# A change to a kernel

A Trainium2 kernel in Tile for eight cores. Each change is traced through the code before it is run; then its result is given, and at the end why.

## The inputs

From the reference program:

~~~python
kernel_name = 'mk_conv_preact_d1_conv_nchw64_8447ec'
_drawn_inputs = setup_float32
def setup_float32(seed: int = 0):
    np.random.seed(seed)
    _w = jnp.asarray
    def _rec_inputs():
        import jax
        import jax.numpy as jnp
        _gk = jax.random.key(0)
        x = -0.0009438 + 1 * jax.random.normal(jax.random.fold_in(_gk, 1), (2, 64, 96, 96), jnp.float32)
        return x
    x = _rec_inputs()
    def _L0_conv_setup():
        import jax, jax.numpy as jnp
        import numpy as np
        C = 64
        def conv1x1(x, w, b):
            return jnp.einsum('bchw,oc->bohw', x, w) + b[None, :, None, None]
        key = jax.random.key(0)
        ks = jax.random.split(key, 7)
        B, H, W = (2, 96, 96)
        s = 1.0 / np.sqrt(C)
        return {'frame': jax.random.normal(ks[0], (B, C, H, W), dtype=jnp.float32), 'theta_w': jax.random.uniform(ks[1], (C, C), jnp.float32, -s, s), 'theta_b': jax.random.uniform(ks[2], (C,), jnp.float32, -s, s), 'phi_w': jax.random.uniform(ks[3], (C, C), jnp.float32, -s, s), 'phi_b': jax.random.uniform(ks[4], (C,), jnp.float32, -s, s), 'W_w': jax.random.uniform(ks[5], (C, C), jnp.float32, -s, s), 'W_b': jax.random.uniform(ks[6], (C,), jnp.float32, -s, s)}
    _L0_conv_all = _L0_conv_setup()
    _L0_conv_in = {k: v for k, v in _L0_conv_all.items() if k in ('theta_w', 'theta_b', 'phi_w', 'phi_b', 'W_w', 'W_b', )}
    del _L0_conv_all
    return {
        "x": x,
        "L0_conv_theta_w": _L0_conv_in["theta_w"],
        "L0_conv_theta_b": _L0_conv_in["theta_b"],
        "L0_conv_phi_w": _L0_conv_in["phi_w"],
        "L0_conv_phi_b": _L0_conv_in["phi_b"],
        "L0_conv_W_w": _L0_conv_in["W_w"],
        "L0_conv_W_b": _L0_conv_in["W_b"],
    }
def setup_float32(seed=0):
    import zlib
    import numpy as np
    out = dict(_drawn_inputs(seed))
    spreads = {}
    factors = {}
    for name, (base, spread) in spreads.items():
        noise = np.random.default_rng([zlib.crc32(name.encode()), seed]).standard_normal(out[name].shape)
        drawn = base * np.exp(spread * noise) if base else spread * noise
        out[name] = jnp.asarray(drawn.astype(out[name].dtype))
    for name, factor in factors.items():
        out[name] = (out[name] * factor).astype(out[name].dtype)
    return out
def setup_inputs():
    return {k: jnp.asarray(v).astype(jnp.bfloat16) for k, v in setup_float32(0).items()}
~~~

## The kernel

This version passes the check below.

~~~python
from concourse import bass, mybir
from concourse.libnrt import (
    PhysicalAddress,
    get_dma_mask_from_physical,
    logical_to_physical_core_id,
)
FP32 = mybir.dt.float32
BF16 = mybir.dt.bfloat16
I32 = mybir.dt.int32
ACT = mybir.ActivationFunctionType
ALU = mybir.AluOpType
AX = mybir.AxisListType
PE = mybir.EngineType.PE
ACTE = mybir.EngineType.Activation
DVE = mybir.EngineType.DVE
POOL = mybir.EngineType.Pool
SP = mybir.EngineType.SP
NB = 2
C = 64
N = 9216
HN = N // 2
NQ = N // 8
HQ = NQ // 2
STAGES = [(0, 4 * k, 4) for k in range(9)] + [(1, 4 * k, 4) for k in range(3)] + [
    (1, 12 + 2 * k, 2) for k in range(11)] + [(1, 34, 1), (1, 35, 1)]
EPS = 1e-5
LIMIT = 1e30
NE = 6
PIECES = [[(0, 0, 512, 0, 0, 0), (0, 512, 512, 1, 0, 1), (0, 1024, 128, 2, 0, 0), (1, 0, 128, 2, 128, 0)],
          [(1, 128, 512, 0, 0, 1), (1, 640, 512, 1, 0, 0)]]
SPAN = [(0, 1280), (1280, 2304)]
def input_shard_spec():
    return {}
def kernel(tc, ins, outs):
    nc = tc.nc
    x = ins["x"]
    tw, tb = ins["L0_conv_theta_w"], ins["L0_conv_theta_b"]
    pw, pb = ins["L0_conv_phi_w"], ins["L0_conv_phi_b"]
    ww, wb = ins["L0_conv_W_w"], ins["L0_conv_W_b"]
    out = outs[0]
    xf = x.rearrange("b c h w -> b c (h w)")
    of = out.rearrange("b c h w -> b c (h w)")
    groups8 = [list(range(8))]
    with tc.sbuf_pool(name="const", bufs=1) as cp, \
         tc.sbuf_pool(name="small", bufs=3) as sp, \
         tc.sbuf_pool(name="ebuf", bufs=1) as ep, \
         tc.psum_pool(name="ps", bufs=1) as pp:
        def ctile(shape, dt, name):
            return cp.tile(shape, dt, name=name)
        xq = [ctile([128, HQ], BF16, f"xq{b}") for b in range(NB)]
        xd = [ctile([128, NQ], BF16, f"xd{b}") for b in range(NB)]
        xr = [ctile([128, HN], BF16, f"xr{b}") for b in range(NB)]
        wts = ctile([C, 3, C], BF16, "wts")
        bia = ctile([C, 2], BF16, "bia")
        wbb = ctile([128, 1], BF16, "wbb")
        def load_q(b):
            nc.sync.dma_start(out=xq[b][:],
                              in_=xf[b, :, bass.ds(no[0], NQ)].rearrange("c (h f) -> h c f", h=2))
        def load_d(b):
            for h in range(2):
                nc.sync.dma_start(out=xd[b][h * C:(h + 1) * C, :], in_=xf[b, :, bass.ds(no[0], NQ)])
        def load_r(b, lo, hi):
            nc.sync.dma_start(out=xr[b][:, lo:hi], in_=xf[b].rearrange("c (h f) -> h c f", h=2)[:, :, lo:hi])
        ri = ctile([128, 128], I32, "ri")
        ci = ctile([128, 128], I32, "ci")
        rj = ctile([128, 128], I32, "rj")
        cj = ctile([128, 128], I32, "cj")
        eq = ctile([128, 128], FP32, "eq")
        gmat = ctile([128, 128], BF16, "gmat")
        cmat = ctile([128, 128], BF16, "cmat")
        bmask = ctile([128, 128], FP32, "bmask")
        idd = ctile([C, 2, C], BF16, "idd")
        ident = ctile([128, 128], BF16, "ident")
        half = ctile([128, 1], FP32, "half")
        ceps = ctile([128, 3], FP32, "ceps")
        tbb = ctile([128, 128], BF16, "tbb")
        wT4 = ctile([128, 4, C], BF16, "wT4")
        SB = [pp.tile([128, 3, 512], FP32, name="SA"), pp.tile([128, 2, 512], FP32, name="SB")]
        ZB = [pp.tile([128, 512], FP32, name=f"Z{p}") for p in range(2)]
        Z = [z[:, 0:HQ // 2] for z in ZB]
        U = pp.tile([128, 512], FP32, name="U")
        V = U
        d_ = [dict() for _ in range(NB)]
        def stats_local(b):
            st = ctile([128, 2, 6], FP32, f"st{b}")
            for k in range(2):
                nc.vector.bn_stats(out=st[:, k, :], in_=xq[b][:, k * (HQ // 2):(k + 1) * (HQ // 2)])
            al = ctile([128, 8, 12], FP32, f"stall{b}")
            with tc.collective(replica_groups=groups8, shared_outs=[al[:]], sems=1) as cc:
                inc = cc.remote_dma_broadcast_einops(al[:], st[:].rearrange("p a b -> p (a b)"),
                                                     remote_sem=cc.sems[0], repeat="R p f -> S p R f")
                cc.wait_inc(cc.sems[0], inc, acquire=[al[:]])
            d_[b]["stall"] = al
        def stats_a(b):
            d = d_[b]
            mv = ctile([128, 2], FP32, f"mv{b}")
            hl = ctile([128, 2, 2], BF16, f"hl{b}")
            nc.vector.bn_aggr(out=mv[:], in_=d["stall"][:].rearrange("p a b -> p (a b)"))
            nc.vector.scalar_tensor_tensor(out=mv[:, 1:2], in0=mv[:, 0:1], scalar=mv[:, 0:1],
                                           in1=mv[:, 1:2], op0=ALU.mult, op1=ALU.add)
            nc.vector.tensor_copy(out=hl[:, 0, :], in_=mv[:])
            nc.vector.tensor_sub(hl[:, 1, :], mv[:], hl[:, 0, :])
            d["hl"] = hl
        def stats_b(b, ps):
            hl = d_[b]["hl"]
            for k in range(2):
                nc.tensor.matmul(ps[:, 0:2], lhsT=gmat[:], rhs=hl[:, k, :], start=(k == 0), stop=(k == 1))
            for k in range(2):
                nc.tensor.matmul(ps[:, 2:3], lhsT=cmat[:], rhs=hl[:, k, 0:1], start=(k == 0), stop=(k == 1))
        def stats_c(b, ps):
            gs = ctile([128, 3], FP32, f"gs{b}")
            nc.vector.tensor_tensor(out=gs[:], in0=ps[:, 0:3], in1=ceps[:], op=ALU.add)
            var = ctile([128, 1], FP32, f"var{b}")
            nc.vector.scalar_tensor_tensor(out=var[:], in0=gs[:, 0:1], scalar=gs[:, 0:1], in1=gs[:, 1:2],
                                           op0=ALU.mult, op1=ALU.subtract)
            nc.vector.tensor_scalar(out=var[:], in0=var[:], scalar1=-EPS, scalar2=-1.0, op0=ALU.min, op1=ALU.mult)
            rstd = ctile([128, 1], FP32, f"rstd{b}")
            nc.gpsimd.tensor_tensor(out=rstd[:], in0=var[:], in1=half[:], op=ALU.pow)
            d_[b].update(gs=gs, rstd=rstd, xc=ctile([128, NQ], BF16, f"xc{b}"),
                         u=ctile([128, 2, HN], BF16, f"u{b}"))
        def norm_m(b, lo, hi, eng):
            sl = xr[b][:, lo:hi]
            eng.tensor_scalar(out=sl, in0=sl, scalar1=d_[b]["gs"][:, 0:1], scalar2=d_[b]["rstd"][:],
                              op0=ALU.subtract, op1=ALU.mult)
        def norm_n(b, lo, hi, eng):
            eng.tensor_scalar(out=d_[b]["xc"][:, lo:hi], in0=xd[b][:, lo:hi], scalar1=d_[b]["gs"][:, 2:3],
                              scalar2=d_[b]["rstd"][:], op0=ALU.subtract, op1=ALU.mult)
        def u_both(b, lo, hi, ps):
            d = d_[b]
            w = hi - lo
            for k in range(2):
                nc.tensor.matmul(ps[:, k * w:(k + 1) * w], lhsT=mt0[:, k, :], rhs=xr[b][:, lo:hi],
                                 start=True, stop=True)
            nc.vector.tensor_scalar(out=d["u"][:, :, lo:hi], in0=ps[:, 0:2 * w].rearrange("p (k w) -> p k w", k=2),
                                    scalar1=cst[:], scalar2=None, op0=ALU.add)
        def u_mm(G, ps):
            b, k = divmod(G, 9)
            nc.tensor.matmul(ps[:], lhsT=mt0[:, 0, :], rhs=xr[b][:, k * 512:(k + 1) * 512], start=True, stop=True)
        def u_out(G, ps):
            b, k = divmod(G, 9)
            u = d_[b]["u"]
            sl = slice(k * 512, (k + 1) * 512)
            nc.vector.tensor_scalar(out=u[:, 0, sl], in0=ps[:], scalar1=cst[:], scalar2=None, op0=ALU.add)
            for h in range(2):
                nc.sync.dma_start(out=u[(1 - h) * C:(2 - h) * C, 1, sl], in_=u[h * C:(h + 1) * C, 0, sl])
        def v_mm(g, lo, dst):
            b, j0, nb = STAGES[g]
            n = min(2, nb)
            nc.tensor.matmul(dst[:, lo * 128:(lo + n) * 128], lhsT=tbb[:],
                             rhs=wT4[:, 0:2 * n, :].rearrange("p a b -> p (a b)"), start=True, stop=False)
            for j in range(lo, lo + n):
                m = (j0 + j) * 128
                nc.tensor.matmul(dst[:, j * 128:(j + 1) * 128], lhsT=xr[b][:, m:m + 128], rhs=pt0[:],
                                 start=False, stop=(j == lo + n - 1))
        free = list(range(NE))
        ebuf = {}
        sums = {}
        land = {}
        trees = {}
        vts = {}
        unread = [ctile([128, NQ], BF16, f"unread{k}") for k in range(3)]
        alltot = ctile([128, 2 * N // 128], FP32, "alltot")
        def quad(b, T):
            return ebuf[b, T // 4][1]
        def scores(g, t, again):
            b, j0, nb = STAGES[g]
            d = d_[b]
            T = 2 * j0 + t
            if T % 4 == 0:
                jb = free.pop(0)
                ebuf[b, T // 4] = (jb, ep.tile([128, 4, NQ], BF16, name=f"e{jb}"))
            acc = g == len(STAGES) - 1
            if t == 0:
                sums[g] = sp.tile([128, 4 if acc else 2 * nb], FP32, name="sumsz" if acc else f"sums{nb}")
                if acc:
                    nc.gpsimd.memset(sums[g][:, 1:2], 0.0)
            ef = quad(b, T)[:].rearrange("p a b -> p (a b)")
            off = (T % 4) // 2 * 2 * NQ
            col = (T // 2) * 128
            sb = SB[t % 2]
            lo, hi = SPAN[t % 2]
            for h, c0, w, bank, bc, r in PIECES[t % 2][0:2] * again + PIECES[t % 2]:
                nc.tensor.matmul(sb[:, bank, bc:bc + w],
                                 lhsT=d["u"][r * C:(r + 1) * C, int(r != h), col:col + 128],
                                 rhs=d["xc"][r * C:(r + 1) * C, c0:c0 + w], start=True, stop=True)
            kw = dict(accum_out=sums[g][:, 2:3]) if acc and t == 1 else {}
            nc.scalar.activation(out=ef[:, off + lo:off + hi],
                                 in_=sb[:].rearrange("p a b -> p (a b)")[:, 0:hi - lo], func=ACT.Exp, **kw)
        def total_of(src, dst):
            w = src.shape[-1]
            buf = unread.pop(0)
            unread.append(buf)
            nc.vector.tensor_scalar(out=buf[:, 0:w], in0=src, scalar1=1.0, scalar2=0.0, op0=ALU.mult, op1=ALU.add,
                                    accum_out=dst)
        def sum_tile(g, t, w=NQ, col=None):
            b, j0, _ = STAGES[g]
            T = 2 * j0 + t
            col = t if col is None else col
            total_of(quad(b, T)[:, T % 4, 0:w], sums[g][:, col:col + 1])
        def halve(g, t):
            b, j0, _ = STAGES[g]
            T = 2 * j0 + t
            w = NQ // 2
            tp = sp.tile([128, w], BF16, name="halves", bufs=3)
            e = quad(b, T)
            nc.gpsimd.tensor_tensor(out=tp[:], in0=e[:, T % 4, 0:w], in1=e[:, T % 4, w:2 * w], op=ALU.add)
            trees[g, t] = tp
        def sum_halves(g, t):
            total_of(trees[g, t][:], sums[g][:, t:t + 1])
        def gather_sums(g):
            w = sums[g].shape[1]
            L = ctile([128, 8, w], FP32, f"land{g}")
            with tc.collective(replica_groups=groups8, shared_outs=[L[:]], sems=1) as cc:
                inc = cc.remote_dma_broadcast_einops(L[:], sums[g][:], remote_sem=cc.sems[0],
                                                     repeat="R p f -> S p R f")
                cc.wait_inc(cc.sems[0], inc, acquire=[L[:]])
            land[g] = L
        def norm_steps(g, src):
            st = {}
            w = 2 * STAGES[g][2]
            first = sum(2 * st_[2] for st_ in STAGES[:g])
            def total():
                st["tot"] = alltot[:, first:first + w]
                if land[g].shape[2] == w:
                    nc.vector.reduce_sum(out=st["tot"], in_=land[g][:].rearrange("p r t -> p t r"), axis=AX.X)
                else:
                    nc.vector.reduce_sum(out=st["tot"], in_=land[g][:].rearrange("p r (t k) -> p t r k", k=2),
                                         axis=AX.XY)
            def recip():
                st["rec"] = sp.tile([128, w], FP32, name=f"rec{w}")
                nc.vector.reciprocal(out=st["rec"][:], in_=st["tot"])
            def scale():
                vts[g] = sp.tile([128, w, C], BF16, name=f"vt{w}")
                nc.vector.tensor_tensor(out=vts[g][:], in0=src[:, 0:w * C].rearrange("p (t c) -> p t c", t=w),
                                        in1=st["rec"][:].unsqueeze(2).to_broadcast([128, w, C]), op=ALU.mult)
            return [total, recip, scale]
        def av(g, t, p):
            b, j0, _ = STAGES[g]
            T = 2 * j0 + t
            e = quad(b, T)
            w = HQ // 2
            for h in range(2):
                lo = h * HQ + p * w
                nc.tensor.matmul(ZB[p][h * C:(h + 1) * C, 0:w], lhsT=vts[g][:, t, :], rhs=e[:, T % 4, lo:lo + w],
                                 start=False, stop=(T == N // 128 - 1))
            if T % 4 == 3 and p == 1:
                free.append(ebuf[b, T // 4][0])
        mine = [[ctile([128, HQ // 2], BF16, f"mine{b}{p}") for p in range(2)] for b in range(NB)]
        every = [ctile([128, 8, HQ // 2], BF16, f"every{k}") for k in range(4)]
        def residual(b, p):
            w = HQ // 2
            nc.tensor.matmul(Z[p], lhsT=ident[:], rhs=xq[b][:, p * w:(p + 1) * w], start=True, stop=False)
        def evac(b, p, act=False):
            if act:
                nc.scalar.activation(out=mine[b][p][:], in_=Z[p], func=ACT.Identity, bias=wbd[:])
            else:
                nc.vector.tensor_scalar(out=mine[b][p][:], in0=Z[p], scalar1=wbd[:], scalar2=None, op0=ALU.add)
        def deliver(b):
            w = HQ // 2
            pieces = [(p, h) for p in range(2) for h in range(2)]
            with tc.collective(replica_groups=groups8, shared_outs=[e[:] for e in every], sems=4,
                               alternate_barrier_sems=True) as cc:
                for arm in tc.SwitchCoreId([POOL, SP], n=256):
                    rank = arm.logical % 8
                    phys = [logical_to_physical_core_id(arm.logical - rank + r, arm.node_id_4, trn_type="TRN2")
                            for r in range(8)]
                    root = PhysicalAddress.from_phys(phys[0], node_id=arm.node_id_4)
                    for k, (p, h) in enumerate(pieces):
                        rows = slice(h * C, (h + 1) * C)
                        cc.remote_dma(every[k][rows, rank, :], mine[b][p][rows, :], remote_sem=cc.sems[k],
                                      pid=root.pnc, routing_id=root.rid,
                                      dma_engine_mask=get_dma_mask_from_physical(arm.pa.phys, phys[0]))
                    if rank:
                        continue
                    due = sum(bin(get_dma_mask_from_physical(q, phys[0])).count("1") for q in phys)
                    for k, (p, h) in enumerate(pieces):
                        rows = slice(h * C, (h + 1) * C)
                        cc.wait_inc(cc.sems[k], due, acquire=[every[k][rows]])
                    for k, (p, h) in enumerate(pieces):
                        nc.sync.dma_start(
                            out=of[b].rearrange("c (r h f) -> h c r f", r=8, h=2)[h, :, :, p * w:(p + 1) * w],
                            in_=every[k][h * C:(h + 1) * C])
        junk = ctile([128, 512], BF16, "junk")
        def warm(n):
            for _ in range(n):
                nc.tensor.matmul(ZB[1][:], lhsT=junk[:, 0:128], rhs=junk[:], start=True, stop=True)
        pid = nc.sync.partition_id()
        no = [nc.sync.snap(pid * NQ + h * HQ) for h in range(2)]
        with tc.manual_schedule(engines={PE, ACTE, DVE, POOL, SP}):
            nc.gpsimd.iota(ri[:], [[0, 128]], base=0, channel_multiplier=1)
            nc.gpsimd.iota(ci[:], [[1, 128]], base=0, channel_multiplier=0)
            nc.scalar.preload_act_table(ACT.Exp)
            load_q(0)
            nc.gpsimd.dma_start(out=wts[:, 0, :], in_=tw[:, :])
            nc.gpsimd.dma_start(out=wts[:, 1, :], in_=pw[:, :])
            nc.gpsimd.dma_start(out=bia[:, 1:2], in_=pb[:].rearrange("(c o) -> c o", o=1))
            load_r(0, 0, 512)
            load_d(0)
            load_q(1)
            load_r(0, 512, 2560)
            load_r(0, 2560, HN)
            load_d(1)
            nc.sync.dma_start(out=wts[:, 2, :], in_=ww[:, :])
            nc.sync.dma_start(out=bia[:, 0:1], in_=tb[:].rearrange("(c o) -> c o", o=1))
            for h in range(2):
                nc.sync.dma_start(out=wbb[h * C:(h + 1) * C, :], in_=wb[:].rearrange("(c o) -> c o", o=1))
            nc.vector.memset(junk[:], 0.0)
            nc.vector.memset(half[:], -0.5)
            nc.vector.memset(ceps[:], 0.0)
            nc.vector.memset(ceps[:, 1:2], EPS)
            nc.vector.memset(tbb[:], 0.0)
            nc.vector.memset(wT4[:], 0.0)
            nc.vector.tensor_scalar(out=rj[:], in0=ri[:], scalar1=63, scalar2=None, op0=ALU.bitwise_and)
            nc.vector.tensor_scalar(out=cj[:], in0=ci[:], scalar1=63, scalar2=None, op0=ALU.bitwise_and)
            nc.vector.tensor_tensor(out=eq[:], in0=rj[:], in1=cj[:], op=ALU.is_equal)
            nc.vector.tensor_scalar(out=cmat[:], in0=eq[:], scalar1=0.5, scalar2=None, op0=ALU.mult)
            nc.vector.tensor_scalar(out=rj[:], in0=rj[:], scalar1=1, scalar2=None, op0=ALU.logical_shift_right)
            nc.vector.tensor_scalar(out=cj[:], in0=cj[:], scalar1=1, scalar2=None, op0=ALU.logical_shift_right)
            nc.vector.tensor_tensor(out=eq[:], in0=rj[:], in1=cj[:], op=ALU.is_equal)
            nc.vector.tensor_scalar(out=gmat[:], in0=eq[:], scalar1=0.25, scalar2=None, op0=ALU.mult)
            nc.vector.tensor_scalar(out=rj[:], in0=ri[:], scalar1=64, scalar2=None, op0=ALU.bitwise_and)
            nc.vector.tensor_scalar(out=cj[:], in0=ci[:], scalar1=64, scalar2=None, op0=ALU.bitwise_and)
            nc.vector.tensor_tensor(out=bmask[:], in0=rj[:], in1=cj[:], op=ALU.is_equal)
            nc.vector.tensor_tensor(out=idd[:, 0, :], in0=ri[0:C, 0:C], in1=ci[0:C, 0:C], op=ALU.is_equal)
            nc.vector.tensor_copy(out=idd[:, 1, :], in_=idd[:, 0, :])
            mt0 = ctile([128, 2, 128], BF16, "mt0")
            pt0 = ctile([128, 128], BF16, "pt0")
            wtd = ctile([C, 2, 2, C], BF16, "wtd")
            cst = ctile([128, 1], FP32, "cst")
            wbd = ctile([128, 1], FP32, "wbd")
            nc.vector.tensor_copy(out=wtd[:, 0], in_=wts[:, 0, :].unsqueeze(1).to_broadcast([C, 2, C]))
            nc.vector.tensor_copy(out=wtd[:, 1], in_=wts[:, 1, :].unsqueeze(1).to_broadcast([C, 2, C]))
            thd = wtd[:, 0].rearrange("p a b -> p (a b)")
            phd = wtd[:, 1].rearrange("p a b -> p (a b)")
            warm(7)
            nc.tensor.matmul(U[:, 0:128], lhsT=phd, rhs=thd, start=True, stop=True)
            nc.tensor.matmul(U[:, 128:129], lhsT=thd, rhs=bia[:, 1:2], start=True, stop=True)
            stats_local(0)
            nc.vector.tensor_tensor(out=mt0[:, 0, :], in0=U[:, 0:128], in1=bmask[:], op=ALU.mult)
            nc.vector.tensor_tensor(out=mt0[:, 1, :], in0=U[:, 0:128], in1=mt0[:, 0, :], op=ALU.subtract)
            nc.vector.tensor_copy(out=cst[:], in_=U[:, 128:129])
            stats_a(0)
            warm(5)
            stats_b(0, ZB[0])
            warm(4)
            stats_c(0, ZB[0])
            norm_m(0, 0, 128, nc.vector)
            norm_n(0, 0, NQ, nc.vector)
            u_both(0, 0, 128, ZB[0])
            warm(1)
            def setup(slot):
                if slot == 0:
                    norm_m(0, 128, 512, nc.vector)
                elif slot == 1:
                    u_both(0, 128, 320, U)
                    u_both(0, 320, 512, ZB[0])
                    norm_m(0, 512, 1024, nc.vector)
                elif slot == 3:
                    u_mm(1, U)
                    u_out(1, U)
                    nc.vector.tensor_tensor(out=ident[:], in0=ri[:], in1=ci[:], op=ALU.is_equal)
                    norm_m(0, 1024, 1536, nc.vector)
                elif slot == 4:
                    nc.tensor.matmul(ZB[0][0:C, 0:128], lhsT=wts[:, 2, :], rhs=idd[:].rearrange("p a b -> p (a b)"),
                                     start=True, stop=True)
                    nc.vector.tensor_copy(
                        out=wT4[0:C].rearrange("p (a b) c -> p a (b c)", a=2),
                        in_=ZB[0][0:C, 0:128].unsqueeze(1).to_broadcast([C, 2, 128]))
                    nc.vector.tensor_copy(out=tbb[0:C, :], in_=bia[:, 0:1].to_broadcast([C, 128]))
                elif slot == 5:
                    u_mm(2, U)
                    u_out(2, U)
                    nc.vector.tensor_copy(out=wbd[:], in_=wbb[:])
                    norm_m(0, 1536, 2048, nc.vector)
                elif slot == 6:
                    nc.tensor.matmul(ZB[0][:, 0:128], lhsT=thd, rhs=wT4[0:C, 0:2, :].rearrange("p a b -> p (a b)"),
                                     start=True, stop=True)
                    nc.vector.tensor_tensor(out=pt0[:], in0=ZB[0][:, 0:128], in1=bmask[:], op=ALU.mult)
                elif slot == 10:
                    stats_local(1)
                elif slot == 20:
                    stats_a(1)
                elif slot in (21, 25, 29):
                    load_r(1, (slot - 21) // 4 * 1536, (slot - 17) // 4 * 1536)
                elif slot == 24:
                    stats_b(1, U)
                    stats_c(1, U)
                if slot % 8 == 0 and 1 <= slot // 8 <= 5:
                    k = slot // 8 + 3
                    norm_m(0, k * 512, (k + 1) * 512, nc.gpsimd)
                if slot in (33, 41):
                    norm_n(1, (slot - 33) // 8 * HQ, (slot - 25) // 8 * HQ, nc.gpsimd)
                if slot >= 48 and slot % 8 < 2:
                    k = 2 * (slot // 8 - 6) + slot % 8
                    if k < 9:
                        norm_m(1, k * 512, (k + 1) * 512, nc.gpsimd)
                if 0 < slot < 13:
                    warm(1)
            plan = {}
            def at(when, fn, *a):
                plan.setdefault(when, []).append(lambda: fn(*a))
            def interleave(when, first, second):
                for k in range(max(len(first), len(second))):
                    for lst in (first, second):
                        if k < len(lst):
                            at(when, lst[k])
            bases = []
            n = 0
            for _, _, nb in STAGES:
                bases.append(n)
                n += 2 * nb
            TOTAL = n
            last = len(STAGES) - 1
            for G, w in zip(range(3, 18), (14, 22, 30, 38, 46, 54, 62, 64, 70, 72, 78, 80, 86, 88, 94)):
                at(w, u_mm, G, U)
                at(w + 0.2, u_out, G, U)
            gx, gy, gz = last - 2, last - 1, last
            for g, (b, _, nb) in enumerate(STAGES):
                nt = 2 * nb
                base, end = bases[g], bases[g] + nt
                for t in range(nt if g < gz else 0):
                    if t == nt - 3:
                        at(base + t + 0.9, halve, g, t)
                        at(base + t + 1.92, sum_halves, g, t)
                    else:
                        at(base + t + 0.9, sum_tile, g, t)
                if g == gz:
                    at(base + 0.12, sum_tile, g, 0)
                    at(base + 0.14, sum_tile, g, 1, 128, 3)
                at(end - 0.06, gather_sums, g)
                if g < gx:
                    for lo in range(0, nb, 2):
                        at(end + 2, v_mm, g, lo, V)
                    for f in norm_steps(g, V):
                        at(end + 2.3, f)
            us = {gx: U[:, 0:256], gy: U[:, 256:384], gz: U[:, 384:512]}
            for g in us:
                at(bases[gz], v_mm, g, 0, us[g])
            for f, w in zip(norm_steps(gx, us[gx]), (0.10, 0.11, 0.13)):
                at(bases[gz] + w, f)
            for g, w in ((gy, TOTAL), (gz, TOTAL + 1)):
                for f in norm_steps(g, us[g]):
                    at(w, f)
            for g, n in ((gx, 4), (gy, 2)):
                for t in range(n):
                    for p in range(2):
                        at(TOTAL - 0.5 if g == gx else TOTAL, av, g, t, p)
            for p in range(2):
                for t in range(2):
                    at(TOTAL + 2, av, gz, t, p)
                at(TOTAL + 2, evac, NB - 1, p, p == 1)
            at(TOTAL + 3, deliver, NB - 1)
            queue = []
            for g in range(gx):
                nt = 2 * STAGES[g][2]
                ready = bases[g] + nt + 5
                if STAGES[g][0] == 1:
                    ready = max(ready, 87)
                queue += [(ready, g, t) for t in range(nt)]
            w = 13
            while queue:
                k = 0
                while queue and k < (3 if 93 < w < 103 else 2) and queue[0][0] <= w:
                    _, g, t = queue.pop(0)
                    for p in range(2):
                        if t == 0 and g in (0, 9):
                            at(w, residual, STAGES[g][0], p)
                        at(min(w, TOTAL - 0.6), av, g, t, p)
                    k += 1
                    if t == 7 and g == 8:
                        for p in range(2):
                            at(w + 0.1, evac, 0, p)
                        at(w + 1, deliver, 0)
                w += 2
            def run(lim):
                for w in sorted(k for k in plan if k <= lim):
                    for f in plan.pop(w):
                        f()
            slot = 0
            for g, (b, j0, nb) in enumerate(STAGES):
                for t in range(2 * nb):
                    scores(g, t, int(84 <= slot < 87))
                    setup(slot)
                    run(slot + 0.5)
                    slot += 1
            run(10 ** 6)
            inr = sp.tile([128, 2 * N // 128], FP32, name="inr", bufs=1)
            inr1 = sp.tile([128, 1], FP32, name="inr1", bufs=1)
            inrb = sp.tile([128, 1], BF16, name="inrb", bufs=1)
            ones = sp.tile([128, 1], BF16, name="ones", bufs=1)
            redo = sp.tile([1, 1], I32, name="redo", bufs=1)
            nc.vector.memset(ones[:], 1.0)
            nc.vector.tensor_scalar(out=inr[:], in0=alltot[:], scalar1=LIMIT, scalar2=None, op0=ALU.is_lt)
            nc.vector.tensor_reduce(out=inr1[:], in_=inr[:], axis=AX.X, op=ALU.min)
            nc.vector.tensor_copy(out=inrb[:], in_=inr1[:])
            nc.tensor.matmul(U[0:1, 0:1], lhsT=inrb[:], rhs=ones[:], start=True, stop=True)
            nc.vector.tensor_scalar(out=redo[:], in0=U[0:1, 0:1], scalar1=127.5, scalar2=None, op0=ALU.is_lt)
        again = nc.values_load(redo[0:1, 0:1], skip_runtime_bounds_check_because="only compared with zero")
        with tc.If(again > 0):
            zsum = ctile([128, HN], FP32, "zsum")
            ub = ctile([128, 2, 128], BF16, "ub")
            xb = ctile([128, 128], BF16, "xb")
            mx = ctile([128, 6], FP32, "mx")
            sm = ctile([128, 6], FP32, "sm")
            nmx = ctile([128, 1], FP32, "nmx")
            tt = ctile([128, 1], FP32, "tt")
            rr = ctile([128, 1], FP32, "rr")
            vf = ctile([128, C], BF16, "vf")
            ef = [ep.tile([128, HN], BF16, name=f"e{k}") for k in range(3)]
            SA = SB[0]
            def raw(b, h, i):
                for j in range(3):
                    r, blk = divmod(3 * i + j, 9)
                    nc.tensor.matmul(SA[:, j, :], lhsT=ub[r * C:(r + 1) * C, int(r != h), :],
                                     rhs=xr[b][r * C:(r + 1) * C, blk * 512:(blk + 1) * 512], start=True, stop=True)
            for b in range(NB):
                nc.vector.memset(zsum[:], 0.0)
                with tc.For_i(0, HN, 128) as m:
                    nc.vector.tensor_copy(out=ub[:], in_=d_[b]["u"][:, :, bass.ds(m, 128)])
                    nc.vector.tensor_copy(out=xb[:], in_=xr[b][:, bass.ds(m, 128)])
                    for h in range(2):
                        for i in range(6):
                            raw(b, h, i)
                            nc.vector.reduce_max(out=mx[:, i:i + 1], in_=SA[:].rearrange("p a b -> p (a b)"), axis=AX.X)
                        nc.vector.reduce_max(out=nmx[:], in_=mx[:], axis=AX.X)
                        nc.vector.tensor_scalar(out=nmx[:], in0=nmx[:], scalar1=-1.0, scalar2=None, op0=ALU.mult)
                        for i in range(6):
                            raw(b, h, i)
                            r, off = divmod(3 * i, 9)
                            nc.scalar.activation(out=ef[r][:, off * 512:(off + 3) * 512],
                                                 in_=SA[:].rearrange("p a b -> p (a b)"), func=ACT.Exp,
                                                 bias=nmx[:], accum_out=sm[:, i:i + 1])
                        nc.vector.reduce_sum(out=tt[:], in_=sm[:], axis=AX.X)
                        nc.vector.reciprocal(out=rr[:], in_=tt[:])
                        nc.tensor.matmul(U[:, 0:C], lhsT=tbb[:], rhs=wT4[:, 0, :], start=True, stop=False)
                        nc.tensor.matmul(U[:, 0:C], lhsT=xb[:], rhs=pt0[:, h * C:(h + 1) * C], start=False, stop=True)
                        nc.vector.tensor_scalar(out=vf[:], in0=U[:, 0:C], scalar1=rr[:], scalar2=None, op0=ALU.mult)
                        for blk in range(9):
                            zt = ZB[blk % 2]
                            sl = slice(blk * 512, (blk + 1) * 512)
                            for r in range(2):
                                nc.tensor.matmul(zt[r * C:(r + 1) * C, :], lhsT=vf[:], rhs=ef[r][:, sl],
                                                 start=True, stop=True)
                            nc.vector.tensor_tensor(out=zsum[:, sl], in0=zt[:], in1=zsum[:, sl], op=ALU.add)
                for h in range(2):
                    nc.sync.dma_start(out=ef[0][h * C:(h + 1) * C, :], in_=xf[b, :, h * HN:(h + 1) * HN])
                nc.vector.scalar_tensor_tensor(out=ef[2][:], in0=zsum[:], scalar=wbd[:], in1=ef[0][:],
                                               op0=ALU.add, op1=ALU.add)
                for h in range(2):
                    nc.sync.dma_start(out=of[b, :, h * HN:(h + 1) * HN], in_=ef[2][h * C:(h + 1) * C, :])
~~~

## The check

Each version is built for the chip and then run in the instruction-level simulator with its race detector on. The run must end, and the outputs must be finite and agree with the reference within bounds. A version can fail by a data race, a semaphore race, a deadlock, NaN or inf, wrong values, a read of memory that it has not written, or a refusal by the build. The simulator fills memory that was never written with NaN and refuses most reads of bytes that still belong to an earlier tile. Tile gives a tile its slot at its first write; tiles of one tag take their slots in the order in which the code first writes them, while other ready work may be reordered; a deadlock over slots is found when the kernel is built.

## Change 1, to the kernel above

~~~diff
--- before.py
+++ after.py
@@ -22,7 +22,7 @@
 NQ = N // 8
 HQ = NQ // 2
 STAGES = [(0, 4 * k, 4) for k in range(9)] + [(1, 4 * k, 4) for k in range(3)] + [
-    (1, 12 + 2 * k, 2) for k in range(11)] + [(1, 34, 1), (1, 35, 1)]
+    (1, 12 + 2 * k, 2) for k in range(10)] + [(1, k, 1) for k in range(32, 36)]
 EPS = 1e-5
 LIMIT = 1e30
 NE = 6
@@ -53,12 +53,12 @@
         wts = ctile([C, 3, C], BF16, "wts")
         bia = ctile([C, 2], BF16, "bia")
         wbb = ctile([128, 1], BF16, "wbb")
-        def load_q(b):
+        def load_q(b, rank):
             nc.sync.dma_start(out=xq[b][:],
-                              in_=xf[b, :, bass.ds(no[0], NQ)].rearrange("c (h f) -> h c f", h=2))
-        def load_d(b):
+                              in_=xf[b, :, rank * NQ:(rank + 1) * NQ].rearrange("c (h f) -> h c f", h=2))
+        def load_d(b, rank):
             for h in range(2):
-                nc.sync.dma_start(out=xd[b][h * C:(h + 1) * C, :], in_=xf[b, :, bass.ds(no[0], NQ)])
+                nc.sync.dma_start(out=xd[b][h * C:(h + 1) * C, :], in_=xf[b, :, rank * NQ:(rank + 1) * NQ])
         def load_r(b, lo, hi):
             nc.sync.dma_start(out=xr[b][:, lo:hi], in_=xf[b].rearrange("c (h f) -> h c f", h=2)[:, :, lo:hi])
         ri = ctile([128, 128], I32, "ri")
@@ -72,7 +72,8 @@
         idd = ctile([C, 2, C], BF16, "idd")
         ident = ctile([128, 128], BF16, "ident")
         half = ctile([128, 1], FP32, "half")
-        ceps = ctile([128, 3], FP32, "ceps")
+        eps = ctile([128, 1], FP32, "eps")
+        epshl = ctile([128, 2, 2], BF16, "epshl")
         tbb = ctile([128, 128], BF16, "tbb")
         wT4 = ctile([128, 4, C], BF16, "wT4")
         SB = [pp.tile([128, 3, 512], FP32, name="SA"), pp.tile([128, 2, 512], FP32, name="SB")]
@@ -103,16 +104,16 @@
             d["hl"] = hl
         def stats_b(b, ps):
             hl = d_[b]["hl"]
-            for k in range(2):
-                nc.tensor.matmul(ps[:, 0:2], lhsT=gmat[:], rhs=hl[:, k, :], start=(k == 0), stop=(k == 1))
+            for k, r in enumerate((epshl[:, 0, :], epshl[:, 1, :], hl[:, 0, :], hl[:, 1, :])):
+                nc.tensor.matmul(ps[:, 0:2], lhsT=gmat[:], rhs=r, start=(k == 0), stop=(k == 3))
             for k in range(2):
                 nc.tensor.matmul(ps[:, 2:3], lhsT=cmat[:], rhs=hl[:, k, 0:1], start=(k == 0), stop=(k == 1))
         def stats_c(b, ps):
             gs = ctile([128, 3], FP32, f"gs{b}")
-            nc.vector.tensor_tensor(out=gs[:], in0=ps[:, 0:3], in1=ceps[:], op=ALU.add)
             var = ctile([128, 1], FP32, f"var{b}")
-            nc.vector.scalar_tensor_tensor(out=var[:], in0=gs[:, 0:1], scalar=gs[:, 0:1], in1=gs[:, 1:2],
-                                           op0=ALU.mult, op1=ALU.subtract)
+            nc.vector.tensor_scalar(out=var[:], in0=ps[:, 0:1], scalar1=ps[:, 0:1], scalar2=ps[:, 1:2],
+                                    op0=ALU.mult, op1=ALU.subtract)
+            nc.vector.tensor_copy(out=gs[:], in_=ps[:, 0:3])
             nc.vector.tensor_scalar(out=var[:], in0=var[:], scalar1=-EPS, scalar2=-1.0, op0=ALU.min, op1=ALU.mult)
             rstd = ctile([128, 1], FP32, f"rstd{b}")
             nc.gpsimd.tensor_tensor(out=rstd[:], in0=var[:], in1=half[:], op=ALU.pow)
@@ -171,7 +172,7 @@
                 ebuf[b, T // 4] = (jb, ep.tile([128, 4, NQ], BF16, name=f"e{jb}"))
             acc = g == len(STAGES) - 1
             if t == 0:
-                sums[g] = sp.tile([128, 4 if acc else 2 * nb], FP32, name="sumsz" if acc else f"sums{nb}")
+                sums[g] = sp.tile([128, 4 if acc else 2 * nb], FP32, bufs=3, name="sumsz" if acc else f"sums{nb}")
                 if acc:
                     nc.gpsimd.memset(sums[g][:, 1:2], 0.0)
             ef = quad(b, T)[:].rearrange("p a b -> p (a b)")
@@ -250,11 +251,14 @@
         def residual(b, p):
             w = HQ // 2
             nc.tensor.matmul(Z[p], lhsT=ident[:], rhs=xq[b][:, p * w:(p + 1) * w], start=True, stop=False)
-        def evac(b, p, act=False):
-            if act:
-                nc.scalar.activation(out=mine[b][p][:], in_=Z[p], func=ACT.Identity, bias=wbd[:])
+        def evac(b, p, part=None):
+            w = HQ // 2
+            lo, hi = (0, w) if part is None else (part * w // 2, (part + 1) * w // 2)
+            if part == 1:
+                nc.scalar.activation(out=mine[b][p][:, lo:hi], in_=Z[p][:, lo:hi], func=ACT.Identity, bias=wbd[:])
             else:
-                nc.vector.tensor_scalar(out=mine[b][p][:], in0=Z[p], scalar1=wbd[:], scalar2=None, op0=ALU.add)
+                nc.vector.tensor_scalar(out=mine[b][p][:, lo:hi], in0=Z[p][:, lo:hi], scalar1=wbd[:], scalar2=None,
+                                        op0=ALU.add)
         def deliver(b):
             w = HQ // 2
             pieces = [(p, h) for p in range(2) for h in range(2)]
@@ -284,30 +288,31 @@
         def warm(n):
             for _ in range(n):
                 nc.tensor.matmul(ZB[1][:], lhsT=junk[:, 0:128], rhs=junk[:], start=True, stop=True)
-        pid = nc.sync.partition_id()
-        no = [nc.sync.snap(pid * NQ + h * HQ) for h in range(2)]
         with tc.manual_schedule(engines={PE, ACTE, DVE, POOL, SP}):
             nc.gpsimd.iota(ri[:], [[0, 128]], base=0, channel_multiplier=1)
             nc.gpsimd.iota(ci[:], [[1, 128]], base=0, channel_multiplier=0)
             nc.scalar.preload_act_table(ACT.Exp)
-            load_q(0)
+            for arm in tc.SwitchCoreId([SP], n=128):
+                rank = arm.logical % 8
+                load_q(0, rank)
+                load_r(0, 0, 512)
+                load_d(0, rank)
+                load_q(1, rank)
+                load_d(1, rank)
             nc.gpsimd.dma_start(out=wts[:, 0, :], in_=tw[:, :])
             nc.gpsimd.dma_start(out=wts[:, 1, :], in_=pw[:, :])
             nc.gpsimd.dma_start(out=bia[:, 1:2], in_=pb[:].rearrange("(c o) -> c o", o=1))
-            load_r(0, 0, 512)
-            load_d(0)
-            load_q(1)
             load_r(0, 512, 2560)
             load_r(0, 2560, HN)
-            load_d(1)
             nc.sync.dma_start(out=wts[:, 2, :], in_=ww[:, :])
             nc.sync.dma_start(out=bia[:, 0:1], in_=tb[:].rearrange("(c o) -> c o", o=1))
             for h in range(2):
                 nc.sync.dma_start(out=wbb[h * C:(h + 1) * C, :], in_=wb[:].rearrange("(c o) -> c o", o=1))
             nc.vector.memset(junk[:], 0.0)
             nc.vector.memset(half[:], -0.5)
-            nc.vector.memset(ceps[:], 0.0)
-            nc.vector.memset(ceps[:, 1:2], EPS)
+            nc.vector.memset(epshl[:], 0.0)
+            nc.vector.memset(eps[:], EPS)
+            nc.vector.tensor_copy(out=epshl[:, 0, 1:2], in_=eps[:])
             nc.vector.memset(tbb[:], 0.0)
             nc.vector.memset(wT4[:], 0.0)
             nc.vector.tensor_scalar(out=rj[:], in0=ri[:], scalar1=63, scalar2=None, op0=ALU.bitwise_and)
@@ -321,6 +326,7 @@
             nc.vector.tensor_scalar(out=rj[:], in0=ri[:], scalar1=64, scalar2=None, op0=ALU.bitwise_and)
             nc.vector.tensor_scalar(out=cj[:], in0=ci[:], scalar1=64, scalar2=None, op0=ALU.bitwise_and)
             nc.vector.tensor_tensor(out=bmask[:], in0=rj[:], in1=cj[:], op=ALU.is_equal)
+            nc.vector.tensor_sub(epshl[:, 1, 1:2], eps[:], epshl[:, 0, 1:2])
             nc.vector.tensor_tensor(out=idd[:, 0, :], in0=ri[0:C, 0:C], in1=ci[0:C, 0:C], op=ALU.is_equal)
             nc.vector.tensor_copy(out=idd[:, 1, :], in_=idd[:, 0, :])
             mt0 = ctile([128, 2, 128], BF16, "mt0")
@@ -328,6 +334,7 @@
             wtd = ctile([C, 2, 2, C], BF16, "wtd")
             cst = ctile([128, 1], FP32, "cst")
             wbd = ctile([128, 1], FP32, "wbd")
+            stats_local(0)
             nc.vector.tensor_copy(out=wtd[:, 0], in_=wts[:, 0, :].unsqueeze(1).to_broadcast([C, 2, C]))
             nc.vector.tensor_copy(out=wtd[:, 1], in_=wts[:, 1, :].unsqueeze(1).to_broadcast([C, 2, C]))
             thd = wtd[:, 0].rearrange("p a b -> p (a b)")
@@ -335,7 +342,6 @@
             warm(7)
             nc.tensor.matmul(U[:, 0:128], lhsT=phd, rhs=thd, start=True, stop=True)
             nc.tensor.matmul(U[:, 128:129], lhsT=thd, rhs=bia[:, 1:2], start=True, stop=True)
-            stats_local(0)
             nc.vector.tensor_tensor(out=mt0[:, 0, :], in0=U[:, 0:128], in1=bmask[:], op=ALU.mult)
             nc.vector.tensor_tensor(out=mt0[:, 1, :], in0=U[:, 0:128], in1=mt0[:, 0, :], op=ALU.subtract)
             nc.vector.tensor_copy(out=cst[:], in_=U[:, 128:129])
@@ -414,12 +420,12 @@
             for G, w in zip(range(3, 18), (14, 22, 30, 38, 46, 54, 62, 64, 70, 72, 78, 80, 86, 88, 94)):
                 at(w, u_mm, G, U)
                 at(w + 0.2, u_out, G, U)
-            gx, gy, gz = last - 2, last - 1, last
+            gw, gx, gy, gz = range(last - 3, last + 1)
             for g, (b, _, nb) in enumerate(STAGES):
                 nt = 2 * nb
                 base, end = bases[g], bases[g] + nt
                 for t in range(nt if g < gz else 0):
-                    if t == nt - 3:
+                    if nt > 2 and t == nt - 3:
                         at(base + t + 0.9, halve, g, t)
                         at(base + t + 1.92, sum_halves, g, t)
                     else:
@@ -428,44 +434,47 @@
                     at(base + 0.12, sum_tile, g, 0)
                     at(base + 0.14, sum_tile, g, 1, 128, 3)
                 at(end - 0.06, gather_sums, g)
-                if g < gx:
+                if g < gw:
                     for lo in range(0, nb, 2):
                         at(end + 2, v_mm, g, lo, V)
                     for f in norm_steps(g, V):
                         at(end + 2.3, f)
-            us = {gx: U[:, 0:256], gy: U[:, 256:384], gz: U[:, 384:512]}
-            for g in us:
-                at(bases[gz], v_mm, g, 0, us[g])
+            us = {gw: U[:, 256:384], gx: U[:, 384:512], gy: U[:, 0:128], gz: U[:, 128:256]}
+            for g, w in ((gw, bases[gx]), (gx, bases[gx]), (gy, bases[gz]), (gz, bases[gz])):
+                at(w, v_mm, g, 0, us[g])
+            for f in norm_steps(gw, us[gw]):
+                at(bases[gy] - 0.04, f)
             for f, w in zip(norm_steps(gx, us[gx]), (0.10, 0.11, 0.13)):
                 at(bases[gz] + w, f)
             for g, w in ((gy, TOTAL), (gz, TOTAL + 1)):
                 for f in norm_steps(g, us[g]):
                     at(w, f)
-            for g, n in ((gx, 4), (gy, 2)):
-                for t in range(n):
+            for g, w in ((gw, bases[gz] + 0.4), (gx, TOTAL - 0.5), (gy, TOTAL)):
+                for t in range(2):
                     for p in range(2):
-                        at(TOTAL - 0.5 if g == gx else TOTAL, av, g, t, p)
+                        at(w, av, g, t, p)
             for p in range(2):
                 for t in range(2):
                     at(TOTAL + 2, av, gz, t, p)
-                at(TOTAL + 2, evac, NB - 1, p, p == 1)
+                for act in range(2):
+                    at(TOTAL + 2, evac, NB - 1, p, act)
             at(TOTAL + 3, deliver, NB - 1)
             queue = []
-            for g in range(gx):
+            for g in range(gw):
                 nt = 2 * STAGES[g][2]
-                ready = bases[g] + nt + 5
+                ready = bases[g] + nt + (7 if g == 0 else 5)
                 if STAGES[g][0] == 1:
                     ready = max(ready, 87)
                 queue += [(ready, g, t) for t in range(nt)]
             w = 13
             while queue:
                 k = 0
-                while queue and k < (3 if 93 < w < 103 else 2) and queue[0][0] <= w:
+                while queue and k < (3 if w in (27, 43, 59, 75) or 93 < w < 103 else 2) and queue[0][0] <= w:
                     _, g, t = queue.pop(0)
                     for p in range(2):
                         if t == 0 and g in (0, 9):
                             at(w, residual, STAGES[g][0], p)
-                        at(min(w, TOTAL - 0.6), av, g, t, p)
+                        at(min(w, bases[gz] + 0.3), av, g, t, p)
                     k += 1
                     if t == 7 and g == 8:
                         for p in range(2):
@@ -479,7 +488,7 @@
             slot = 0
             for g, (b, j0, nb) in enumerate(STAGES):
                 for t in range(2 * nb):
-                    scores(g, t, int(84 <= slot < 87))
+                    scores(g, t, int(slot == 85))
                     setup(slot)
                     run(slot + 0.5)
                     slot += 1
~~~

### Trace

1. Diff, in order.
 - `STAGES`: ten nb=2 stages from j0=12, then nb=1 at 32..35. This affects `sums1`, `vt2`, `rec2`, `land*`, `alltot`.
 - `load_q/load_d`: static rank slices of `xf` into `xq`, `xd`.
 - `ceps` becomes `eps` [128,1] FP32 and `epshl` [128,2,2] BF16.
 - `stats_b`: four matmuls into `ps[:,0:2]`. `stats_c`: a `tensor_scalar` with PSUM scalars, then a copy to `gs`.
 - `sums` gets an explicit `bufs=3`.
 - `evac` by column halves on two engines.
 - `pid`/`no` removed; a `SwitchCoreId([SP], n=128)` holds seven DMAs.
 - `stats_local(0)` earlier.
 - Tail: `gw`, new `us` columns of bank U, new `av` times, queue limits, `again` only at slot 85.

2. STAGES. Blocks of batch 1: 0..11, then 12+2k for k=0..9 ends at 30,31, then 32..35: all 36. Slots: 72+24+40+8=144, so `TOTAL`=144. Bases: g9=72, g12=96, g21=132, gw(22)=136, gx=138, gy=140, gz(25)=142. `alltot` widths add up to 144 = 2·9216/128.

3. Loads. Does anything still use `no`? Only `load_q` and `load_d` did, and both now take `rank`. Slice rank·1152..+1152 with rank = `arm.logical % 8` ends at 9216 for rank 7, in bounds. Each arm writes `xq0`, `xr0[0:512]`, both halves of `xd0`, `xq1`, `xd1`: the same tiles in every arm. Remaining `load_r(0,512,2560)` and `(2560,HN)` complete `xr[0]`. All consumers come later in program order. The body of `SwitchCoreId` is unprinted; `deliver` puts SP DMAs into arms too, with n=256, but how n=128 is counted is not shown. Seven DMAs against 128 leaves no visible fault. That remains a small unknown.

4. Epsilon. `memset(epshl)`, `memset(eps)`, copy into `epshl[:,0,1:2]`, and later `tensor_sub` into `epshl[:,1,1:2]`: all bytes are written before `stats_b(0)`. `gmat` has 0.25 on rows with equal `(p&63)>>1`: four rows out of 128, so the eps columns sum to bf16(eps)+remainder in column 1 and 0 in column 0. Flags: start at k=0, stop at k=3, all on the same two columns, then the `cmat` group starts. Its start clears bits of the bank, not data, as the Trainium skill's PSUM page states, and the first group is finished. Values hold.

5. `stats_c`. `in0=ps[:,0:1]`, scalars `ps[:,0:1]` and `ps[:,1:2]`: is a second PSUM tensor read as zeros? The PSUM page limits VectorE to one PSUM tensor input but says pointer scalars do not count; both are FP32, as the shared scalar dtype requires, and start on the same quadrant. Result mean² − (E2+eps); then min with −EPS and ×−1 gives var+eps. `gs` is copied afterwards, before `norm_m` reads columns 0 and 2. `gs[:,1:2]` has no other reader. Closes.

6. `stats_local(0)` moved up. DVE waits for `xq0` before the `wtd` copies; neither `bn_stats` nor the broadcast needs `wtd` or PE. POOL issued the `wts` loads before it. No wait points backwards.

7. Quad buffers, NE=6. Queue: g0 ready 15, g1..g8 ready 8k+13, g9 87, g10 93, g11 101, g12+k 105+4k. Walk: 15,17,19,21 do g0 pairs; 23,25 g1 0..3; 27 (three) g1 4,5,6; 29 g1 7 and g2 0; 33 g2 3,4; 37 g2 7, g3 0; 41 g3 3,4; 43 (three) g3 5,6,7; 45 g4 0,1; then pairs to g8 6,7 at 83. Batch 1: 87..93 g9; 95 g10 0-2; 97 3-5; 99 6,7; 101 g11 0-2; 103 3,4; 105 5,6; 107 g11 7 and g12 0; 109 1,2; 111 g12 3, g13 0; onward g(12+k) tile 3 at 111+4k.
 Frees by quad: q0 17, q1 21, q2 25, q5 37, q7 43, q17 83, q18 89, q23 107, q24 111, q29 131. Quad i pops at slot 4i and needs quad i−6 freed by 4i−0.5: q0 by 23.5, q5 by 43.5, q18 by 95.5, q24 by 119.5, q29 by 139.5. All hold, so `free.pop(0)` never fails and the releasing matmuls precede the new scores on PE.

8. ZB. Does a `warm` or a setup matmul overwrite an open sum? `residual(0,·)` is at 15; `warm(1)` ends at slot 12 and ZB[0] setup use ends at slot 6. `evac(0,·)` at 83.1, residual of batch 1 at 87. Closed by `if 0 < slot < 13`.

9. vt slots, three each. `vt8`: g3 scale at 34.3, g0 last read 21; g11 scale 98.3, g8 last read 83. `vt4`: g15 scale 114.3, g12 last read 111; g21 scale 138.3, g18 last read 135. `vt2`: four tiles gw,gx,gy,gz; gz scales at 145, gw's `av` at 142.4. PE has that `av` ahead of the gz `av` at 146, so no cycle. `rec2` is likewise freed by gw's scale. `sums1` holds three tiles (gw,gx,gy) in three slots; gz uses `sumsz`.

10. Bank U at the end. At key 138: `v_mm(21)` on 0:256 was inserted first, then gw on 256:384, gx on 384:512. Each is a start matmul followed by its accumulates before the next start, so cleared bits hit only finished groups. g21's scale at 138.3 reads 0:256; gy and gz overwrite 0:128 and 128:256 at 142, after it. gw reads at 139.96, before. gx reads 384:512 at 142.13, whose data gy/gz do not write. gy and gz scales come at 144 and 145; the final `U[0:1,0:1]` matmul later.

11. Sums before reads. gw gathers at 137.94 after sums at 136.9, 137.9; its total at 139.96. gx: 139.94 against 142.10. gy: 141.94 against 144. gz: column 3 takes the first 128 of t=1 at 142.14, though `scores(gz,1)` is slot 143. Unwritten read? `SPAN[0]` is 0..1280, so t=0 already wrote those 128. Columns 0, 1 (memset), 2 (`accum_out`), 3 are complete before gather 143.94. With nt=2 the `halve` branch is off and `sum_tile` covers both tiles.

12. av order: queue remainder at 142.3, gw 142.4, gx 143.5, gy 144, gz 146. `vts[21]` (138.3) and `vts[gw]` (139.96) precede. stop falls on T=71 in gz.

13. `evac` halves: w=288, DVE 0:144 and ACT 144:288 of the same `Z[p]`. The PSUM page says ScalarE and VectorE reads of one bank × quadrant collide even on disjoint columns. Is there an order? Both accesses are on one tile `ZB[p]`, and Tile serializes two engines on the same bank of a tensor; `manual_schedule` shows no sign of dropping dependencies, since the kernel carries no waits of its own between its engines. `mine` columns 0:288 are filled completely before `remote_dma`.

14. `again` at slot 85 only drops repeated start matmuls of identical value. Space: `land` loses 128 bytes and gains two of 64; `eps`/`epshl` replace `ceps`. One more collective has its own landing tile. Nothing grows in raw bytes.

15. Weighing: no certain fault was found. The riskiest new access is the DVE and ACT pair on one PSUM bank in `evac`, closed by Tile's bank-level ordering on `ZB[p]`; the PSUM scalars follow. The remaining doubt is the unprinted `SwitchCoreId` with `n=128`. The forecast is a pass.

Verdict before the run: it passes the check (chance of passing: 83 in 100).

### Result

The version passed the check.

## Why change 1 passed

A near version was refused by the build:

~~~text
ValueError: I-1131: both tensor inputs of this Vector instruction are in PSUM, and the engine takes the second as zeros. Copy one of them to SBUF first
I-1131 was traced at kernel.py:137
~~~

From that version to this one:

~~~diff
--- before.py
+++ after.py
@@ -112,6 +112,6 @@
             gs = ctile([128, 3], FP32, f"gs{b}")
             var = ctile([128, 1], FP32, f"var{b}")
-            nc.vector.scalar_tensor_tensor(out=var[:], in0=ps[:, 0:1], scalar=ps[:, 0:1], in1=ps[:, 1:2],
-                                           op0=ALU.mult, op1=ALU.subtract)
+            nc.vector.tensor_scalar(out=var[:], in0=ps[:, 0:1], scalar1=ps[:, 0:1], scalar2=ps[:, 1:2],
+                                    op0=ALU.mult, op1=ALU.subtract)
             nc.vector.tensor_copy(out=gs[:], in_=ps[:, 0:3])
             nc.vector.tensor_scalar(out=var[:], in0=var[:], scalar1=-EPS, scalar2=-1.0, op0=ALU.min, op1=ALU.mult)
~~~

The easiest place to break was `stats_c`. The kernel before the change first moved the sums out of PSUM with `out=gs[:], in0=ps[:, 0:3], in1=ceps[:]`, which has one PSUM tensor input, and then worked on `gs` in SBUF. The change computes `var` straight from `ps`.

The line that keeps it right is `in0=ps[:, 0:1], scalar1=ps[:, 0:1], scalar2=ps[:, 1:2]` on `tensor_scalar`: one PSUM tensor, and two [128,1] pointer scalars. The near version used `scalar_tensor_tensor` with `in0=ps[:, 0:1]` and `in1=ps[:, 1:2]`. I-1131 names that: both tensor inputs in PSUM, the second taken as zeros. The lines that differ are this one instruction.

The rule comes from the message and from the Trainium skill's PSUM page: at most one PSUM tensor input for VectorE, pointer scalars not counted. The page adds that the chip reports no error; it is the build that refuses.

Had the zeros been used (not run), mean² − 0 would meet `op0=ALU.min` with −EPS, leaving EPS as the variance, and `rstd` about 316.

The value is also right: `epshl` through `gmat` adds eps to column 1, so the subtraction gives −(variance + eps).

The trace in hindsight. The forecast was right. Step 5 decided it: it asked whether a second PSUM tensor is read as zeros and closed the question on the pointer-scalar exception, the very point that the near version fails on. One detail of step 5 is wrong, since `norm_m` reads only column 0 of `gs` and it is `norm_n` that reads column 2. Recounted: TOTAL 144, the quad frees at 17, 21, 37, 43, 89, 107, 111 and 131, and the vt reads all hold. Step 14's "Nothing grows" holds for raw bytes (12 against 12, 128 against 128); landing tiles go from 25 to 26.

Step 3 left `SwitchCoreId` with `n=128` open, and step 13 guessed that `manual_schedule` keeps Tile's bank ordering. The pass settles the first for the build and simulator only. The second rests on Tile serializing two engines on the same bank of a tensor.

To carry over. When a Vector instruction is moved from SBUF copies to reading PSUM directly, count its tensor inputs in PSUM: one is allowed, and [P,1] pointer scalars do not count, so the choice of instruction form decides.
